# A change to a kernel

A Trainium2 kernel in raw Bass. Each change is traced through the code before it is run; then its result is given, and at the end why.

## The inputs

From the reference program:

~~~python
kernel_name = 'mk_adaln_ffn_d1_seqx_r2_1dd338'
~~~

The reference program's inputs, by name, type and shape:

~~~text
x: float32 [4, 1024, 512]
cond_512: float32 [4, 256]
L0_cond_W: float32 [1536, 512]
L0_cond_b: float32 [512]
L0_ffn_w1: float32 [2048, 512]
L0_ffn_b1: float32 [2048]
L0_ffn_w2: float32 [512, 2048]
L0_ffn_b2: float32 [512]
~~~

## The kernel

This version passes the check below. Parts that the changes do not touch are left out, as marked.

~~~python
from contextlib import ExitStack
import concourse.bass as bass
from concourse import mybir
ALU = mybir.AluOpType
ACT = mybir.ActivationFunctionType
AX = mybir.AxisListType
F32 = mybir.dt.float32
F32R = mybir.dt.float32r
BF16 = mybir.dt.bfloat16
I32 = mybir.dt.int32
I16 = mybir.dt.int16
I8 = mybir.dt.int8
U8 = mybir.dt.uint8
P = 128
TB = 512
EPS = 1e-8
LOWEST = -3.0e38
INT_EDGE = 2.0 ** 31
BANKS = 8
CONDB_AT, B1_AT = 64, 128
def adaln_quantized_ffn(nc, x, cond, cond_w, cond_b, w1, b1, w2, b2, out):
    B, S, D = x.shape
    C = cond.shape[1]
    F = w1.shape[0]
    T = B * S
    NB = T // TB
    KD = D // P
    FT = F // P
    TJ = TB // P
    KC = 2 * KD
    CK = C // P
    Q = P // 4
    SLOTS = NB // 2
    EARLY = NB - 2
    FQ = FT // 4
    WC = 4 * D
    HALF = TB // 2
    HB = FT * TB
    assert S == 2 * TB and D == TB and F == WC and NB == 2 * B == 2 * KD and NB % 4 == 0
    R = 32
    CG = P // R
    TQ = TB // R
    assert CG == KD
# ... lines 44 to 47 left out
    cw_rows = cond_w.rearrange("(k p) o -> p k o", p=P)
    w1_chunks = w1.rearrange("(c j p) d -> c p j d", p=P, j=4)
    w2_chunks = w2.rearrange("(c p) f -> c p f", p=P)
    s2_row = nc.dram_tensor("s2_row", [D], F32, kind="Internal").ap()
    spill = nc.dram_tensor("hidden_spill", [SLOTS, P, HB], F32, kind="Internal").ap()
    with ExitStack() as ctx:
        def sb(name, shape, dt=F32, stack=ctx):
            return stack.enter_context(nc.sbuf_tensor(name, shape, dt))
        def sem(name):
            return ctx.enter_context(nc.semaphore(name))
# ... lines 58 to 63 left out
        xsum = sb("xsum", [P, NB * KD])
        raw_max = sb("raw_max", [P, NB * KD])
        bias1 = sb("bias1", [P, KD, B])
        bias1_inv = sb("bias1_inv", [P, KD, B])
        top1 = sb("top1", [P, B, KD])
        col = sb("col", [P, 1])
        s_in = sb("s_in", [P, 1])
        s_in_inv = sb("s_in_inv", [P, 1])
        wmax = sb("wmax", [P, 2, 4])
        winv = sb("winv", [P, 2, 4])
        sw1 = sb("sw1", [P, FT])
        sw2 = sb("sw2", [P, KD])
        s1 = sb("s1", [P, FT])
        s1_inv = sb("s1_inv", [P, FT])
        qb1 = sb("qb1", [P, FT])
        qb1_t = sb("qb1_t", [P, FT])
        qb1_i = sb("qb1_i", [P, FT], I32)
        hmax = sb("hmax", [P, FT])
        htop = sb("htop", [P, FT])
        s_h = sb("s_h", [P, 1])
        s_h_inv = sb("s_h_inv", [P, 1])
        s_quant = sb("s_quant", [P, FT])
        s2_b = sb("s2_b", [P, D])
        b2_b = sb("b2_b", [P, D])
        steps = sb("steps", [P, 2, 4, TB], I16)
        w1_t = sb("w1_t", [P, FT, KD, P], BF16)
        w2_t = sb("w2_t", [P, FT, D], BF16)
        pool_r = sb("pool_r", [P, NB * 1024])
        pool_q = sb("pool_q", [P, 2 * WC])
        with ExitStack() as first:
            x_in = sb("x_in", [P, 2, TJ * D], F32, first)
            x_hi = sb("x_hi", [P, 2, KD, TB], F32R, first)
            x_lo = sb("x_lo", [P, 2, KD, TB], F32R, first)
# ... lines 97 to 102 left out
        cw_rest = pool_r[:, KD * D:3 * KD * D].rearrange("p (k o) -> p k o", k=KC)
        w_steps = pool_r[:, 3 * KD * D:3 * KD * D + WC // 4].bitcast(I8)
        w_bf = [pool_r[:, 3 * KD * D + WC // 4:3 * KD * D + WC // 4 + WC // 2].bitcast(BF16),
                pool_r[:, WC // 2:WC].bitcast(BF16)]
        rows = pool_r[:, 15 * WC // 4:4 * WC]
        cond_rows = rows[0:B, 0:C].rearrange("b (k p) -> b k p", k=CK)
        condb_rows = rows[0:KD, C:C + P]
        b1_rows = rows[0:FT, C + P:C + 2 * P]
        bias_in = rows[:, 0:(KD + CK) * Q].rearrange("p (k q) -> p k q", q=Q)
        act_q = pool_r[:, :].bitcast(BF16)
        x_res = pool_r
        w_in = pool_q[:, :].rearrange("p (b c) -> p b c", b=2)
        hid_q = [w1_t[:, :, :, :].rearrange("p f k q -> p f (k q)"),
                 pool_q[:, :].bitcast(BF16).rearrange("p (f t) -> p f t", t=TB)]
        bias_parts = steps[:, 0, 0:2, :].bitcast(F32).rearrange("p a b -> p (a b)")
        diag = steps[:, 1, 3, :].bitcast(F32)[:, 0:P]
        w_steps_late = steps[:, 0, 2:4, :].bitcast(I8).rearrange("p a t -> p (a t)")
        w_bf_late = steps[:, :, :, :].bitcast(BF16)[:, 1, :, :].rearrange("p a t -> p (a t)")
        b2_tmp = steps[:, 1, 0:2, :].bitcast(F32).rearrange("p a b -> p (a b)")
        steps_u8 = steps[:, :, :, :].bitcast(U8).rearrange("p a b t -> p (a b t)")
        bank = [ctx.enter_context(nc.psum_tensor(f"bank{i}", [P, 512], F32)) for i in range(BANKS)]
        XT = bank[0:4]
        REL = bank[4:8]
        x0_landed = [sem(f"x0_landed{j}") for j in range(TJ)]
        x_landed = [sem("x_landed0"), sem("x_landed1")]
        cw_landed = [sem(f"cw_landed{k}") for k in range(KD)]
        rest_landed = sem("rest_landed")
        rows_landed = sem("rows_landed")
        b2_landed = sem("b2_landed")
        w_landed = [sem("w_landed0"), sem("w_landed1")]
        zeroed = sem("zeroed")
        ident_ready = sem("ident_ready")
        dve_step = sem("dve_step")
        cols_turned = sem("cols_turned")
        cw_hi_ready = sem("cw_hi_ready")
        cw_lo_ready = sem("cw_lo_ready")
        x_turned = sem("x_turned")
        hi_ready = sem("hi_ready")
        lo_ready = sem("lo_ready")
        rel_done = sem("rel_done")
        rel_taken = sem("rel_taken")
        winv_ready = sem("winv_ready")
        sw_ready = sem("sw_ready")
        w_steps_ready = sem("w_steps_ready")
        w_bf_ready = sem("w_bf_ready")
        w_turned = [sem("w_turned0"), sem("w_turned1")]
        cols_taken = sem("cols_taken")
        mean_ready = sem("mean_ready")
# ... lines 151 to 157 left out
        act_steps_ready = sem("act_steps_ready")
        first_act_ready = sem("first_act_ready")
        s_h_ready = sem("s_h_ready")
        act_q_ready = sem("act_q_ready")
        s2_out = sem("s2_out")
        s2_landed = sem("s2_landed")
        h_done = sem("h_done")
        h_taken = sem("h_taken")
# ... lines 166 to 176 left out
        last_pieces = [(j, bank[TJ + j], slice(0, D)) for j in range(TJ - 1)]
        last_pieces += [(TJ - 1, bank[BANKS - 1], slice(0, D // 2)), (TJ - 1, bank[0], slice(D // 2, D))]
        block = ctx.enter_context(nc.Block())
        @block.sync
        def _(sp):
            def load_x(n, par):
                for c in range(CG):
                    sp.dma_start(x_in[c * R:(c + 1) * R, par, :].rearrange("i (q e) -> i q e", q=TQ),
                                 x_squares[n, c, :, :, :]).then_inc(x_landed[par], 16)
            def load_w(chunks, n, par):
                dst = w_in[:, par, :]
                src = chunks[bass.ds(n, 1)]
                if chunks is w1_chunks:
                    dst = dst.rearrange("p (j d) -> p j d", j=4)
                    src = src.rearrange("a p j d -> (a p) j d")
                else:
                    src = src.rearrange("a p f -> (a p) f")
                sp.dma_start(dst, src).then_inc(w_landed[par], 16)
            for j in range(TJ):
                sp.dma_start(x_in[:, 0, j * D:(j + 1) * D], x_blocks[0, :, j, :]).then_inc(x0_landed[j], 16)
            for k in range(1, KD):
                sp.dma_start(cw_in[:, k, :], cw_turned[0, :, k, :]).then_inc(cw_landed[k], 16)
            sp.dma_start(x_in[:, 1, :].rearrange("p (j d) -> p j d", d=D), x_blocks[1]).then_inc(x_landed[1], 16)
            for par in range(2):
                sp.sem_inc(spilled[par], 16)
                sp.sem_inc(reloaded[par], 16)
            def load_chunk(c):
                if c < KD:
                    load_w(w1_chunks, c, c % 2)
                else:
                    load_w(w2_chunks, c - KD, c % 2)
            def turn_w(c):
                sp.wait_ge(w_bf_ready, c + 1)
                if c < KD:
                    dst = w1_t[:, 4 * c:4 * c + 4, :, :].rearrange("p f k q -> p (f k) q")
                else:
                    dst = w2_t[:, :, (c - KD) * P:(c - KD + 1) * P]
                sp.dma_start_transpose(dst, w_bf[c % 2] if c < EARLY else w_bf_late).then_inc(w_turned[c % 2], 16)
            for c in range(2):
                sp.wait_ge(x_turned, KD * (c + 1))
                load_x(c + 2, c)
                load_chunk(c)
            for n in range(1, NB - 1):
                if n + 3 < NB:
                    sp.wait_ge(x_turned, KD * (n + 2))
                    load_x(n + 3, (n + 1) % 2)
                if n == NB - 4:
                    sp.dma_start(cw_rest[:, 0:KD, :], cw_turned[1]).then_inc(rest_landed, 16)
                    sp.dma_start(cw_rest[:, KD:KC, :], cw_rows[:, 2 * KD:3 * KD, :]).then_inc(rest_landed, 16)
                sp.wait_ge(w_steps_ready, 4 * n)
                load_chunk(n + 1)
                turn_w(n - 1)
            sp.dma_start(b2_b[:, :], b2.partition_broadcast(P)).then_inc(b2_landed, 16)
            for n in range(SLOTS):
                sp.wait_ge(spilled[n % 2], 16 + 16 * FQ * (n // 2))
                for q in range(FQ):
                    sp.wait_ge(h_taken, BANKS + FT * n + 4 * (q + 1))
                    sp.dma_start(spill[n, :, q * 4 * TB:(q + 1) * 4 * TB],
                                 hidden[:, n * HB + q * 4 * TB:n * HB + (q + 1) * 4 * TB]).then_inc(spilled[n % 2], 16)
                if n >= 2:
                    turn_w(EARLY + n - 2)
            sp.wait_ge(sw_ready, NB)
            sp.dma_start(s2_row.rearrange("(c p) -> p c", p=P), sw2[:, :], allow_slow_non_contiguous=True
                         ).then_inc(s2_out, 16)
            sp.wait_ge(s2_out, 16)
            sp.dma_start(s2_b[:, :], s2_row.partition_broadcast(P)).then_inc(s2_landed, 16)
            for i in range(SLOTS):
                sp.wait_ge(h_done, FT * (2 * i + 2))
                sp.wait_ge(xres_landed[i % 2], 16 * (i // 2))
                sp.dma_start(x_res[:, i * WC:(i + 1) * WC].rearrange("p (j d) -> p j d", d=D), x_blocks[i + SLOTS]
                             ).then_inc(xres_landed[i % 2], 16)
            for par in range(2):
                sp.wait_ge(spilled[par], 16 + 16 * FQ * SLOTS // 2)
            def reload(n, it, par):
                sp.wait_ge(reloaded[par], 16 + 16 * FQ * it)
                for q in range(FQ):
                    sp.wait_ge(hid_ready, 2 + FQ * n + q + 1)
                    sp.dma_start(
                        hidden[:, bass.ds(n * HB + q * 4 * TB, 4 * TB)],
                        spill[bass.ds(n, 1), :, q * 4 * TB:(q + 1) * 4 * TB].rearrange("a p c -> (a p) c")
                    ).then_inc(reloaded[par], 16)
            def store(n, slot, blk, par):
                sp.wait_ge(y_taken, 2 + n + 1)
                sp.dma_start(out_blocks[bass.ds(blk, 1), :, :, :].rearrange("a p j d -> (a p) j d"),
                             x_res[:, bass.ds(slot * WC, WC)].rearrange("p (j d) -> p j d", d=D)
                             ).then_inc(stored[par], 16)
            with sp.Fori(0, SLOTS // 2) as it:
                for par in range(2):
                    reload(2 * it + par, it, par)
                for par in range(2):
# ... lines 267 to 269 left out
                    sp.wait_ge(xres_landed[par], 16 * (SLOTS // 2 + it))
                    sp.dma_start(x_res[:, bass.ds(n * WC, WC)].rearrange("p (j d) -> p j d", d=D),
                                 x_blocks[bass.ds(n, 1), :, :, :].rearrange("a p j d -> (a p) j d")
                                 ).then_inc(xres_landed[par], 16)
            for n in range(SLOTS - 1):
                store(n + SLOTS, n, n, n % 2)
            n = SLOTS - 1
            for i, (j, _, cols) in enumerate(last_pieces):
                sp.wait_ge(y_taken, 2 + NB - 1 + i + 1)
                sp.dma_start(out_blocks[n, :, j, cols],
                             x_res[:, n * WC + j * D + cols.start:n * WC + j * D + cols.stop]
                             ).then_inc(stored[1], 16)
            sp.wait_ge(stored[0], 16 * SLOTS)
            sp.wait_ge(stored[1], 16 * (SLOTS - 1 + len(last_pieces)))
        @block.gpsimd
        def _(pool):
            pool.memset(ident[:, :], 0.0).then_inc(zeroed, 1)
            pool.memset(ident_bf[:, :], 0.0).then_inc(zeroed, 1)
            pool.wait_ge(zeroed, 2)
            for m in (ident, ident_bf):
                pool.affine_select(out=m[:, :], in_=m[:, :], compare_op=ALU.not_equal, fill=1.0, base=0,
                                   pattern=[[-1, P]], channel_multiplier=1).then_inc(ident_ready, 1)
            for n in range(2, NB):
                for k in range(KD):
                    pool.wait_ge(hi_ready, KD * n + k + 1)
                    pool.tensor_tensor(x_lo[:, n % 2, k, :], x_t[:, k, :], x_hi[:, n % 2, k, :].bitcast(F32),
                                       ALU.subtract).then_inc(lo_ready, 1)
        @block.tensor
        def _(pe):
            pe.wait_ge(ident_ready, 2)
            def keep_warm(products, moving, free_bank):
                for _ in range(products):
                    pe.matmul(free_bank[:, 0:moving.shape[-1]], ident_bf[:, :], moving, start=True, stop=True)
            def turned_by_pe(n, j, k):
                return pe.transpose(XT[k][:, j * P:(j + 1) * P],
                                    x_in[:, n, j * D:(j + 1) * D].rearrange("p (r k) -> p k r", k=KD)[:, k, :],
                                    ident[:, :])
            def product(n, k, ot, w, v):
                return pe.matmul(REL[ot][:, :], w[:, k, ot * P:(ot + 1) * P], v[:, n % 2, k, :],
                                 start=(k == 0 and w is cw_hi and v is x_hi),
                                 stop=(k == KD - 1 and w is cw_lo))
            def relation(n, ot):
                pe.wait_ge(rel_taken, KD * (n - 1) + ot + 1)
                for k in range(KD):
                    if ot == 0:
                        pe.wait_ge(lo_ready, KD * n + k + 1)
                    for w, v in ((cw_hi, x_hi), (cw_hi, x_lo), (cw_lo, x_hi)):
                        mm = product(n, k, ot, w, v)
                mm.then_inc(rel_done, 1)
            keep_warm(26, ident_bf[:, :], REL[0])
            for j in range(TJ):
                pe.wait_ge(x0_landed[j], 16)
                for k in range(KD):
                    mm = turned_by_pe(0, j, k)
                    if j == TJ - 1:
                        mm.then_inc(x_turned, 1)
                keep_warm(3, ident_bf[:, :], REL[1])
            for k in range(KD - 1):
# ... lines 328 to 350 left out
            for ot in range(KD):
                product(0, k, ot, cw_hi, x_lo)
                product(0, k, ot, cw_lo, x_hi).then_inc(rel_done, 1)
                if ot == 0:
                    pe.wait_ge(x_landed[1], 16)
                    pe.wait_ge(cols_taken, 1)
                    for kk in range(KD):
                        for j in range(TJ):
                            mm = turned_by_pe(1, j, kk)
                        mm.then_inc(x_turned, 1)
            for n in range(1, NB - 1):
                for ot in range(KD):
# ... lines 363 to 382 left out
            def spread_top(count):
                pe.wait_ge(top_ready, count)
                pe.matmul(XT[0][:, 0:P], ones_col[:, 0:1].to_broadcast([P, P]), diag, start=True, stop=True
                          ).then_inc(top_spread, 1)
            warm_w1 = w1_t[:, 0, :, :].rearrange("p k q -> p (k q)")
            pe.wait_ge(rel_taken, NB * KD - 1)
            for par in range(2):
                pe.wait_ge(w_turned[par], 16 * KD // 2)
            keep_warm(4, warm_w1, bank[6])
            spread_top(1)
            keep_warm(5, warm_w1, bank[6])
            def product1(n, ft):
                pe.wait_ge(h_taken, FT * n + ft + 1)
                for k in range(KD):
                    mm = pe.matmul(bank[ft % BANKS][:, :], w1_t[:, ft, k, :],
                                   act_q[:, bass.ds(n * (KD * TB) + k * TB, TB)],
                                   start=(k == 0), stop=(k == KD - 1))
                mm.then_inc(h_done, 1)
            pe.wait_ge(h_taken, BANKS)
            for h in range(2):
                pe.wait_ge(first_act_ready, h + 1)
                for ft in range(BANKS):
                    pe.matmul(bank[ft][:, h * HALF:(h + 1) * HALF], w1_t[:, ft, 0, :],
                              act_q[:, h * HALF:(h + 1) * HALF], start=(h == 0), stop=False)
            for k in range(1, KD):
                pe.wait_ge(first_act_ready, k + 2)
                for ft in range(BANKS):
                    mm = pe.matmul(bank[ft][:, :], w1_t[:, ft, k, :], act_q[:, k * TB:(k + 1) * TB],
# ... lines 411 to 421 left out
            for par in range(2):
                pe.wait_ge(w_turned[par], 16 * NB // 2)
            keep_warm(6, w2_t[:, 0, :], bank[2])
            spread_top(2)
            keep_warm(5, w2_t[:, 0, :], bank[2])
            pe.sem_inc(y_done, 1)
            def product2(n, par, tiles, first=False):
                for ft in range(FT):
                    if first and 0 < ft < 4:
                        pe.wait_ge(first_hid_ready, ft + 2)
                    elif not (first and ft == 0) and ft % 4 == 0:
                        pe.wait_ge(hid_ready, 2 + FQ * n + ft // 4 + 1)
                    for j in tiles:
                        if first and ft == 0 and j % 2 == 0:
                            pe.wait_ge(first_hid_ready, j // 2 + 1)
                        mm = pe.matmul(bank[TJ * par + j][:, :], hid_q[par][:, ft, j * P:(j + 1) * P],
                                       w2_t[:, ft, :], start=(ft == 0), stop=(ft == FT - 1))
                mm.then_inc(y_done, 1)
# ... lines 440 to 448 left out
            pe.wait_ge(y_taken, NB - 1 + 1)
            for i, (j, y_bank, cols) in enumerate(last_pieces):
                if i == TJ:
                    pe.wait_ge(y_taken, NB + 1)
                for ft in range(FT):
                    if i == 0 and ft % 4 == 0:
                        pe.wait_ge(hid_ready, 2 + FQ * (NB - 1) + ft // 4 + 1)
                    mm = pe.matmul(y_bank[:, cols], hid_q[1][:, ft, j * P:(j + 1) * P], w2_t[:, ft, cols],
                                   start=(ft == 0), stop=(ft == FT - 1))
                mm.then_inc(y_done, 1)
        @block.scalar
        def _(act):
            def take_hi(n, k):
                act.wait_ge(x_turned, KD * n + k + 1)
                act.activation(x_hi[:, n % 2, k, :], XT[k][:, :] if n < 2 else x_t[:, k, :],
                               ACT.Copy, accum_out=xsum[:, n * KD + k:n * KD + k + 1]).then_inc(hi_ready, 1)
            def quantize_w(c):
                early = c < EARLY
                as_int, as_bf = (w_steps, w_bf[c % 2]) if early else (w_steps_late, w_bf_late)
                act.wait_ge(winv_ready, c + 1)
                act.wait_ge(w_bf_ready, c)
                for j in range(4):
                    t = 0 if c >= KD else j
                    act.activation(as_int[:, j * D:(j + 1) * D], w_in[:, c % 2, j * D:(j + 1) * D], ACT.Copy,
                                   scale=winv[:, c % 2, t:t + 1]).then_inc(w_steps_ready, 1)
                act.wait_ge(w_steps_ready, 4 * (c + 1))
                if early and c >= 2:
                    act.wait_ge(w_turned[c % 2], 16 * (c // 2))
                elif c > EARLY:
                    act.wait_ge(w_turned[EARLY % 2], 16 * NB // 2)
                act.activation(as_bf, as_int, ACT.Copy).then_inc(w_bf_ready, 1)
            act.sem_inc(act_q_ready, 2)
            act.sem_inc(act_steps_ready, SLOTS + 1)
            act.dma_start(cw_in[:, 0, :], cw_turned[0, :, 0, :]).then_inc(cw_landed[0], 16)
            act.dma_start(cond_rows, cond.rearrange("b (k p) -> b k p", p=P)).then_inc(rows_landed, 16)
            act.dma_start(condb_rows, cond_b.rearrange("(k p) -> k p", p=P)).then_inc(rows_landed, 16)
            act.dma_start(b1_rows, b1.rearrange("(k p) -> k p", p=P)).then_inc(rows_landed, 16)
            for k in range(KD):
                act.wait_ge(cw_landed[k], 16)
                act.activation(cw_hi[:, k, :], cw_in[:, k, :], ACT.Copy).then_inc(cw_hi_ready, 1)
                take_hi(0, k)
            for n in range(NB - 1):
                for k in range(KD):
                    take_hi(n + 1, k)
                if n > 0:
                    quantize_w(n - 1)
            act.wait_ge(last_peaked, 1)
            act.activation(raw[:, (NB * KD - 1) * TB:NB * KD * TB], REL[KD - 1][:, :], ACT.Copy).then_inc(last_taken, 1)
            act.wait_ge(last_taken, 1)
            act.wait_ge(s_in_ready, 1)
            for par in range(2):
                act.wait_ge(w_turned[par], 16 * EARLY // 2)
            act_steps = steps_u8[:, 0:KD * TB]
            def quantize_act(n):
                act.wait_ge(act_q_ready, 1 + n)
                for k in range(KD):
                    ins = act.activation(act_steps[:, k * TB:(k + 1) * TB],
                                         raw[:, (n * KD + k) * TB:(n * KD + k + 1) * TB], ACT.Identity,
                                         scale=s_in_inv[:, 0:1], bias=bias1_inv[:, k, n // 2:n // 2 + 1])
                ins.then_inc(act_steps_ready, 1)
                act.wait_ge(act_steps_ready, SLOTS + 1 + n + 1)
                act.activation(act_q[:, n * KD * TB:(n + 1) * KD * TB], act_steps, ACT.Copy
                               ).then_inc(act_q_ready, 1)
            for n in range(1, NB):
                quantize_act(n)
            act.wait_ge(first_act_ready, KD + 1)
            for c in range(EARLY, NB):
                quantize_w(c)
            def quantize_hidden(n, slot, q):
                act.wait_ge(hid_ready, FQ * n + q + 1)
                for f in range(4):
                    ft = 4 * q + f
                    ins = act.activation(steps[:, q % 2, f, :], hidden[:, bass.ds(slot * HB + ft * TB, TB)],
                                         ACT.Copy, scale=s_quant[:, ft:ft + 1])
                ins.then_inc(steps_ready, 1)
            act.wait_ge(s_h_ready, 1)
            act.activation(s_quant[:, :], s1[:, :], ACT.Copy, scale=s_h_inv[:, 0:1]).then_inc(s_quant_ready, 1)
            act.wait_ge(s_quant_ready, 1)
            act.sem_inc(steps_ready, 1)
            for q in range(1, FQ):
                quantize_hidden(0, 0, q)
            for q in range(FQ):
                quantize_hidden(1, 1, q)
            with act.Fori(2, SLOTS) as slot:
                for q in range(FQ):
                    quantize_hidden(slot, slot, q)
            with act.Fori(0, SLOTS // 2) as it:
                for par in range(2):
                    slot = 2 * it + par
                    act.wait_ge(reloaded[par], 16 + 16 * FQ * (it + 1))
                    for q in range(FQ):
                        quantize_hidden(SLOTS + slot, slot, q)
        @block.vector
        def _(dve):
            done = [0]
            def step(ins):
                done[0] += 1
                ins.then_inc(dve_step, 1)
                dve.wait_ge(dve_step, done[0])
            def mark(ins):
                done[0] += 1
                ins.then_inc(dve_step, 1)
                return done[0]
            def take_lo(n, k):
                dve.wait_ge(hi_ready, KD * n + k + 1)
                dve.tensor_tensor(x_lo[:, n, k, :], XT[k][:, :], x_hi[:, n, k, :].bitcast(F32),
                                  ALU.subtract).then_inc(lo_ready, 1)
            def turn_x(n):
                dve.wait_ge(x_landed[n % 2], 16 * (CG * (n // 2) + n % 2))
                dve.wait_ge(rel_done, KD * (n - 1))
                squares = x_in[:, n % 2, :].rearrange("p (q r k) -> p k q r", q=TQ, k=KD)
                for k in range(KD):
                    if n > 2:
                        dve.wait_ge(lo_ready, KD * (n - 1) + k + 1)
                    dve.transpose(x_t[:, k, :].rearrange("p (q i) -> p q i", i=R),
                                  squares[:, k, :, :]).then_inc(x_turned, 1)
            def take_relation(n, ot):
                dve.wait_ge(rel_done, KD * n + ot + 1)
                dve.tensor_scalar(raw[:, (n * KD + ot) * TB:(n * KD + ot + 1) * TB], REL[ot][:, :], 1.0, None,
                                  ALU.mult, ALU.max, accum_out=raw_max[:, n * KD + ot:n * KD + ot + 1]
                                  ).then_inc(rel_taken, 1)
            def scale_w(n):
                w2_rows = n >= KD
                cols = 1 if w2_rows else 4
                par = n % 2
                dve.wait_ge(w_landed[par], 16 * (n // 2 + 1))
                step(dve.tensor_reduce(wmax[:, par, 0:cols], w_in[:, par, :].rearrange("p (j d) -> p j d", j=cols),
                                       AX.X, ALU.max, apply_absolute_value=True))
                step(dve.tensor_scalar(wmax[:, par, 0:cols], wmax[:, par, 0:cols], EPS, 1.0 / 127.0,
                                       ALU.max, ALU.mult))
                dve.tensor_copy(sw2[:, n - KD:n - KD + 1] if w2_rows else sw1[:, 4 * n:4 * n + 4],
                                wmax[:, par, 0:cols]).then_inc(sw_ready, 1)
                dve.reciprocal(winv[:, par, 0:cols], wmax[:, par, 0:cols]).then_inc(winv_ready, 1)
            step(dve.memset(ones_col[:, :], 1.0))
            step(dve.memset(hmax[:, :], LOWEST))
            step(dve.memset(raw_max[:, :], LOWEST))
            for k in range(KD):
                dve.wait_ge(cw_landed[k], 16)
                dve.wait_ge(cw_hi_ready, k + 1)
                dve.tensor_tensor(cw_lo[:, k, :], cw_in[:, k, :], cw_hi[:, k, :].bitcast(F32), ALU.subtract
                                  ).then_inc(cw_lo_ready, 1)
                take_lo(0, k)
# ... lines 591 to 604 left out
            for n in range(1, NB - 1):
                turn_x(n + 1)
                take_relation(n, 0)
                if n == NB - 2:
# ... lines 609 to 612 left out
                    dve.wait_ge(mean_ready, 1)
                    dve.tensor_scalar(bias_in[:, 0:KD, 0:B], bias_in[:, 0:KD, 0:B], 1.0 / S, None, ALU.mult
                                      ).then_inc(mean_ready, 1)
                scale_w(n - 1)
                for ot in range(1, KD - 1):
                    take_relation(n, ot)
                take_relation(n, KD - 1)
            by_batch = raw_max[:, :].rearrange("p (b h k) -> p h b k", h=2, k=KD)
            n = NB - 1
            dve.wait_ge(bias_done, 1)
            dve.tensor_copy(bias_parts, XT[0][:, :]).then_inc(parts_ready, 1)
            take_relation(n, 0)
            take_relation(n, 1)
            dve.wait_ge(bias_done, 2)
            for k in range(KD):
                ins = dve.tensor_scalar(bias1[:, k, :], XT[3][:, k * B:(k + 1) * B],
                                        condb_col[:, k:k + 1], None, ALU.add)
            step(ins)
            take_relation(n, 2)
            dve.wait_ge(rel_taken, NB * KD - 1)
            step(dve.tensor_tensor(top1[:, :, :], by_batch[:, 0], by_batch[:, 1], ALU.max))
            step(dve.tensor_tensor(top1[:, :, :], top1[:, :, :],
                                   bias1[:, :, :].rearrange("p k b -> p b k"), ALU.add))
            step(dve.tensor_reduce(col[:, :], top1[:, :, :], AX.XY, ALU.max))
            def scale_of(count, scale, inverse):
                dve.tensor_scalar(diag, ident[:, :], col[:, 0:1], None, ALU.mult).then_inc(top_ready, 1)
                dve.wait_ge(top_spread, count)
                all_tops = XT[0][:, 0:P]
                step(dve.tensor_scalar(all_tops, all_tops, 1.0 / 255.0, EPS / 255.0, ALU.mult, ALU.max,
                                       accum_out=scale[:, :]))
                step(dve.reciprocal(inverse[:, :], scale[:, :]))
            dve.wait_ge(rel_done, NB * KD)
            dve.tensor_scalar(bias_parts, REL[KD - 1][:, :], bias1[:, KD - 1, B - 1:B], col[:, 0:1],
                              ALU.add, ALU.max, accum_out=col[:, :]).then_inc(last_peaked, 1)
            dve.wait_ge(last_peaked, 1)
            scale_of(1, s_in, s_in_inv)
            for i, (k, cols) in enumerate([(0, slice(0, HALF)), (0, slice(HALF, TB))]
                                          + [(k, slice(0, TB)) for k in range(1, KD)]):
                at = slice(k * TB + cols.start, k * TB + cols.stop)
                step(dve.tensor_scalar(steps[:, 1, k, cols], raw[:, at], bias1[:, k, 0:1],
                                       s_in_inv[:, 0:1], ALU.add, ALU.mult))
                dve.tensor_scalar(act_q[:, at], steps[:, 1, k, cols], 0.0, 255.0,
                                  ALU.max, ALU.min).then_inc(first_act_ready, 1)
                if i == 0:
                    dve.wait_ge(last_taken, 1)
# ... lines 658 to 661 left out
            dve.sem_inc(act_steps_ready, 1)
            def rounded(value, as_int, kept):
                step(dve.tensor_copy(as_int, value))
                step(dve.tensor_scalar(kept, value, -INT_EDGE, INT_EDGE, ALU.max, ALU.min))
                step(dve.tensor_tensor(value, value, kept, ALU.subtract))
                step(dve.tensor_tensor(value, value, as_int, ALU.add))
            step(dve.tensor_scalar(s1[:, :], sw1[:, :], s_in[:, 0:1], None, ALU.mult))
            step(dve.reciprocal(s1_inv[:, :], s1[:, :]))
            step(dve.tensor_tensor(qb1[:, :], b1_col[:, :], s1_inv[:, :], ALU.mult))
            rounded(qb1[:, :], qb1_i[:, :], qb1_t[:, :])
            def take_h(n, slot, spill_wait):
                if spill_wait is None:
                    dve.wait_ge(act_steps_ready, 1 + SLOTS * slot)
                else:
                    dve.wait_ge(*spill_wait)
                dve.wait_ge(h_taken, BANKS + FT * n)
                for ft in range(FT):
                    dve.wait_ge(h_done, FT * n + ft + 1)
                    dve.tensor_scalar(hidden[:, bass.ds(slot * HB + ft * TB, TB)], bank[ft % BANKS][:, :],
                                      qb1[:, ft:ft + 1], hmax[:, ft:ft + 1], ALU.add, ALU.max,
                                      accum_out=hmax[:, ft:ft + 1]).then_inc(h_taken, 1)
            for slot in range(SLOTS):
                take_h(slot, slot, None)
                if slot % 2 == 0:
                    scale_w(EARLY + slot // 2)
            for slot in range(SLOTS):
                if slot == 1:
                    dve.wait_ge(b2_landed, 16)
                    dve.wait_ge(s2_landed, 16)
                    for par in range(2):
                        dve.wait_ge(w_turned[par], 16 * NB // 2)
                    step(dve.reciprocal(b2_tmp, s2_b[:, :]))
                    step(dve.tensor_tensor(b2_b[:, :], b2_b[:, :], b2_tmp, ALU.mult))
                take_h(SLOTS + slot, slot, (spilled[slot % 2], 16 + 16 * FQ * (slot // 2 + 1)))
            dve.wait_ge(h_taken, BANKS + FT * NB)
            step(dve.tensor_tensor(htop[:, :], hmax[:, :], s1[:, :], ALU.mult))
            step(dve.tensor_reduce(col[:, :], htop[:, :], AX.X, ALU.max))
            scale_of(2, s_h, s_h_inv)
            dve.sem_inc(s_h_ready, 1)
            dve.sem_inc(hid_ready, 2)
            def cast_hidden(n, q, par):
                dve.wait_ge(steps_ready, FQ * n + q + 1)
                if q == 0:
                    dve.wait_ge(y_done, n)
                dve.tensor_scalar(hid_q[par][:, 4 * q:4 * q + 4, :], steps[:, q % 2, :, :], 0.0, 255.0,
                                  ALU.max, ALU.min).then_inc(hid_ready, 1)
            last_x = (SLOTS - 1) * WC
            def finish_last():
                for i, (j, y_bank, cols) in enumerate(last_pieces):
                    y, xs = y_bank[:, cols], x_res[:, last_x + j * D + cols.start:last_x + j * D + cols.stop]
                    dve.wait_ge(y_done, NB - 1 + 2 + i)
                    step(dve.tensor_tensor(y, y, s2_b[:, cols], ALU.mult))
                    dve.tensor_tensor(xs, xs, y, ALU.add).then_inc(y_taken, 1)
            def finish(n, par, slot, landed, casts=()):
                xs = [x_res[:, bass.ds(slot * WC + j * D, D)] for j in range(TJ)]
                ys = [bank[TJ * par + j][:, :] for j in range(TJ)]
                dve.wait_ge(xres_landed[par], landed)
                for j in range(TJ):
                    dve.tensor_tensor(xs[j], xs[j], b2_b[:, :], ALU.add).then_inc(sums_ready, 1)
                dve.wait_ge(y_done, n + 2)
                for j in range(TJ):
                    dve.tensor_tensor(ys[j], ys[j], s2_b[:, :], ALU.mult).then_inc(sums_ready, 1)
                for q in casts:
                    cast_hidden(n + 2, q, par)
# ... lines 726 to 729 left out
            dve.sem_inc(y_taken, 1)
            for f, cols in [(0, slice(0, HALF)), (0, slice(HALF, TB))] + [(f, slice(0, TB)) for f in range(1, 4)]:
                step(dve.tensor_scalar(steps[:, 0, f, cols], hidden[:, f * TB + cols.start:f * TB + cols.stop],
                                       s1[:, f:f + 1], s_h_inv[:, 0:1], ALU.mult, ALU.mult))
                dve.tensor_scalar(hid_q[0][:, f, cols], steps[:, 0, f, cols], 0.0, 255.0, ALU.max, ALU.min
                                  ).then_inc(first_hid_ready, 1)
            dve.wait_ge(first_hid_ready, 5)
            dve.sem_inc(hid_ready, 1)
            cast_hidden(0, 1, 0)
            step(dve.tensor_scalar(s2_b[:, :], s2_b[:, :], s_h[:, 0:1], None, ALU.mult))
            step(dve.tensor_scalar(b2_b[:, :], b2_b[:, :], s_h_inv[:, 0:1], None, ALU.mult))
            cast_hidden(0, 2, 0)
# ... lines 742 to 766 left out
_INS = ['x', 'cond_512', 'L0_cond_W', 'L0_cond_b', 'L0_ffn_w1', 'L0_ffn_b1', 'L0_ffn_w2', 'L0_ffn_b2']
def kernel(**inputs):
# ... lines 769 to 774 left out
    for name in _INS:
        a = _np.ascontiguousarray(inputs[name])
        arrays[f"in_{name}_dram"] = a
        args.append(nc.dram_tensor(f"in_{name}_dram", a.shape, _mybir.dt.from_np(a.dtype), kind="ExternalInput").ap())
    shape = inputs['x'].shape
    args.append(nc.dram_tensor("out_dram", shape, _mybir.dt.float32, kind="ExternalOutput").ap())
# ... lines 781 to 784 left out
~~~

## The check

Each version is built for the chip and then run in the instruction-level simulator with its race detector on. The run must end, and the outputs must be finite and agree with the reference within bounds. A version can fail by a data race, a semaphore race, a deadlock, NaN or inf, wrong values, a read of memory that it has not written, or a refusal by the build. The simulator fills memory that was never written with NaN and refuses most reads of bytes that still belong to an earlier tile.

## Change 1, to the kernel above

~~~diff
--- before.py
+++ after.py
@@ -31,7 +31,6 @@
     CK = C // P
     Q = P // 4
     SLOTS = NB // 2
-    EARLY = NB - 2
     FQ = FT // 4
     WC = 4 * D
     HALF = TB // 2
@@ -116,9 +115,9 @@
                  pool_q[:, :].bitcast(BF16).rearrange("p (f t) -> p f t", t=TB)]
         bias_parts = steps[:, 0, 0:2, :].bitcast(F32).rearrange("p a b -> p (a b)")
         diag = steps[:, 1, 3, :].bitcast(F32)[:, 0:P]
-        w_steps_late = steps[:, 0, 2:4, :].bitcast(I8).rearrange("p a t -> p (a t)")
-        w_bf_late = steps[:, :, :, :].bitcast(BF16)[:, 1, :, :].rearrange("p a t -> p (a t)")
-        b2_tmp = steps[:, 1, 0:2, :].bitcast(F32).rearrange("p a b -> p (a b)")
+        w_rows = [w_in[:, c % 2, :] for c in range(NB - 1)] + [x_in[:, 0, :]]
+        w_bfs = [w_bf[c % 2] for c in range(NB - 1)] + [x_in[:, 1, WC // 2:WC].bitcast(BF16)]
+        b2_tmp = steps[:, 0, 2:4, :].bitcast(F32).rearrange("p a b -> p (a b)")
         steps_u8 = steps[:, :, :, :].bitcast(U8).rearrange("p a b t -> p (a b t)")
         bank = [ctx.enter_context(nc.psum_tensor(f"bank{i}", [P, 512], F32)) for i in range(BANKS)]
         XT = bank[0:4]
@@ -130,6 +129,7 @@
         rows_landed = sem("rows_landed")
         b2_landed = sem("b2_landed")
         w_landed = [sem("w_landed0"), sem("w_landed1")]
+        last_w_landed = sem("last_w_landed")
         zeroed = sem("zeroed")
         ident_ready = sem("ident_ready")
         dve_step = sem("dve_step")
@@ -183,15 +183,12 @@
                 for c in range(CG):
                     sp.dma_start(x_in[c * R:(c + 1) * R, par, :].rearrange("i (q e) -> i q e", q=TQ),
                                  x_squares[n, c, :, :, :]).then_inc(x_landed[par], 16)
-            def load_w(chunks, n, par):
-                dst = w_in[:, par, :]
-                src = chunks[bass.ds(n, 1)]
-                if chunks is w1_chunks:
-                    dst = dst.rearrange("p (j d) -> p j d", j=4)
-                    src = src.rearrange("a p j d -> (a p) j d")
+            def load_chunk(c):
+                landed = w_landed[c % 2] if c < NB - 1 else last_w_landed
+                if c < KD:
+                    sp.dma_start(w_rows[c].rearrange("p (j d) -> p j d", j=4), w1_chunks[c]).then_inc(landed, 16)
                 else:
-                    src = src.rearrange("a p f -> (a p) f")
-                sp.dma_start(dst, src).then_inc(w_landed[par], 16)
+                    sp.dma_start(w_rows[c], w2_chunks[c - KD]).then_inc(landed, 16)
             for j in range(TJ):
                 sp.dma_start(x_in[:, 0, j * D:(j + 1) * D], x_blocks[0, :, j, :]).then_inc(x0_landed[j], 16)
             for k in range(1, KD):
@@ -200,18 +197,13 @@
             for par in range(2):
                 sp.sem_inc(spilled[par], 16)
                 sp.sem_inc(reloaded[par], 16)
-            def load_chunk(c):
-                if c < KD:
-                    load_w(w1_chunks, c, c % 2)
-                else:
-                    load_w(w2_chunks, c - KD, c % 2)
             def turn_w(c):
                 sp.wait_ge(w_bf_ready, c + 1)
                 if c < KD:
                     dst = w1_t[:, 4 * c:4 * c + 4, :, :].rearrange("p f k q -> p (f k) q")
                 else:
                     dst = w2_t[:, :, (c - KD) * P:(c - KD + 1) * P]
-                sp.dma_start_transpose(dst, w_bf[c % 2] if c < EARLY else w_bf_late).then_inc(w_turned[c % 2], 16)
+                sp.dma_start_transpose(dst, w_bfs[c]).then_inc(w_turned[c % 2], 16)
             for c in range(2):
                 sp.wait_ge(x_turned, KD * (c + 1))
                 load_x(c + 2, c)
@@ -223,23 +215,28 @@
                 if n == NB - 4:
                     sp.dma_start(cw_rest[:, 0:KD, :], cw_turned[1]).then_inc(rest_landed, 16)
                     sp.dma_start(cw_rest[:, KD:KC, :], cw_rows[:, 2 * KD:3 * KD, :]).then_inc(rest_landed, 16)
-                sp.wait_ge(w_steps_ready, 4 * n)
-                load_chunk(n + 1)
+                if n == NB - 3:
+                    sp.wait_ge(x_turned, KD * (n + 2))
+                    load_chunk(NB - 1)
+                if n < NB - 2:
+                    sp.wait_ge(w_steps_ready, 4 * n)
+                    load_chunk(n + 1)
                 turn_w(n - 1)
             sp.dma_start(b2_b[:, :], b2.partition_broadcast(P)).then_inc(b2_landed, 16)
+            turn_w(NB - 2)
+            sp.wait_ge(sw_ready, NB)
+            sp.dma_start(s2_row.rearrange("(c p) -> p c", p=P), sw2[:, :], allow_slow_non_contiguous=True
+                         ).then_inc(s2_out, 16)
+            sp.wait_ge(w_turned[1], 16 * (NB // 2 - 1))
+            turn_w(NB - 1)
+            sp.wait_ge(s2_out, 16)
+            sp.dma_start(s2_b[:, :], s2_row.partition_broadcast(P)).then_inc(s2_landed, 16)
             for n in range(SLOTS):
                 sp.wait_ge(spilled[n % 2], 16 + 16 * FQ * (n // 2))
                 for q in range(FQ):
                     sp.wait_ge(h_taken, BANKS + FT * n + 4 * (q + 1))
                     sp.dma_start(spill[n, :, q * 4 * TB:(q + 1) * 4 * TB],
                                  hidden[:, n * HB + q * 4 * TB:n * HB + (q + 1) * 4 * TB]).then_inc(spilled[n % 2], 16)
-                if n >= 2:
-                    turn_w(EARLY + n - 2)
-            sp.wait_ge(sw_ready, NB)
-            sp.dma_start(s2_row.rearrange("(c p) -> p c", p=P), sw2[:, :], allow_slow_non_contiguous=True
-                         ).then_inc(s2_out, 16)
-            sp.wait_ge(s2_out, 16)
-            sp.dma_start(s2_b[:, :], s2_row.partition_broadcast(P)).then_inc(s2_landed, 16)
             for i in range(SLOTS):
                 sp.wait_ge(h_done, FT * (2 * i + 2))
                 sp.wait_ge(xres_landed[i % 2], 16 * (i // 2))
@@ -462,21 +459,20 @@
                 act.wait_ge(x_turned, KD * n + k + 1)
                 act.activation(x_hi[:, n % 2, k, :], XT[k][:, :] if n < 2 else x_t[:, k, :],
                                ACT.Copy, accum_out=xsum[:, n * KD + k:n * KD + k + 1]).then_inc(hi_ready, 1)
-            def quantize_w(c):
-                early = c < EARLY
-                as_int, as_bf = (w_steps, w_bf[c % 2]) if early else (w_steps_late, w_bf_late)
+            def round_w(c):
                 act.wait_ge(winv_ready, c + 1)
                 act.wait_ge(w_bf_ready, c)
                 for j in range(4):
                     t = 0 if c >= KD else j
-                    act.activation(as_int[:, j * D:(j + 1) * D], w_in[:, c % 2, j * D:(j + 1) * D], ACT.Copy,
+                    act.activation(w_steps[:, j * D:(j + 1) * D], w_rows[c][:, j * D:(j + 1) * D], ACT.Copy,
                                    scale=winv[:, c % 2, t:t + 1]).then_inc(w_steps_ready, 1)
+            def cast_w(c):
                 act.wait_ge(w_steps_ready, 4 * (c + 1))
-                if early and c >= 2:
+                if c == NB - 1:
+                    act.wait_ge(x_turned, KD * NB)
+                elif c >= 2:
                     act.wait_ge(w_turned[c % 2], 16 * (c // 2))
-                elif c > EARLY:
-                    act.wait_ge(w_turned[EARLY % 2], 16 * NB // 2)
-                act.activation(as_bf, as_int, ACT.Copy).then_inc(w_bf_ready, 1)
+                act.activation(w_bfs[c], w_steps, ACT.Copy).then_inc(w_bf_ready, 1)
             act.sem_inc(act_q_ready, 2)
             act.sem_inc(act_steps_ready, SLOTS + 1)
             act.dma_start(cw_in[:, 0, :], cw_turned[0, :, 0, :]).then_inc(cw_landed[0], 16)
@@ -491,13 +487,18 @@
                 for k in range(KD):
                     take_hi(n + 1, k)
                 if n > 0:
-                    quantize_w(n - 1)
+                    round_w(n - 1)
+                    cast_w(n - 1)
+            round_w(NB - 2)
+            cast_w(NB - 2)
+            round_w(NB - 1)
             act.wait_ge(last_peaked, 1)
             act.activation(raw[:, (NB * KD - 1) * TB:NB * KD * TB], REL[KD - 1][:, :], ACT.Copy).then_inc(last_taken, 1)
             act.wait_ge(last_taken, 1)
+            cast_w(NB - 1)
             act.wait_ge(s_in_ready, 1)
             for par in range(2):
-                act.wait_ge(w_turned[par], 16 * EARLY // 2)
+                act.wait_ge(w_turned[par], 16 * (NB // 2 - 1))
             act_steps = steps_u8[:, 0:KD * TB]
             def quantize_act(n):
                 act.wait_ge(act_q_ready, 1 + n)
@@ -507,13 +508,12 @@
                                          scale=s_in_inv[:, 0:1], bias=bias1_inv[:, k, n // 2:n // 2 + 1])
                 ins.then_inc(act_steps_ready, 1)
                 act.wait_ge(act_steps_ready, SLOTS + 1 + n + 1)
+                if n == NB - 2:
+                    act.wait_ge(w_turned[0], 16 * NB // 2)
                 act.activation(act_q[:, n * KD * TB:(n + 1) * KD * TB], act_steps, ACT.Copy
                                ).then_inc(act_q_ready, 1)
             for n in range(1, NB):
                 quantize_act(n)
-            act.wait_ge(first_act_ready, KD + 1)
-            for c in range(EARLY, NB):
-                quantize_w(c)
             def quantize_hidden(n, slot, q):
                 act.wait_ge(hid_ready, FQ * n + q + 1)
                 for f in range(4):
@@ -571,8 +571,11 @@
                 w2_rows = n >= KD
                 cols = 1 if w2_rows else 4
                 par = n % 2
-                dve.wait_ge(w_landed[par], 16 * (n // 2 + 1))
-                step(dve.tensor_reduce(wmax[:, par, 0:cols], w_in[:, par, :].rearrange("p (j d) -> p j d", j=cols),
+                if n == NB - 1:
+                    dve.wait_ge(last_w_landed, 16)
+                else:
+                    dve.wait_ge(w_landed[par], 16 * (n // 2 + 1))
+                step(dve.tensor_reduce(wmax[:, par, 0:cols], w_rows[n].rearrange("p (j d) -> p j d", j=cols),
                                        AX.X, ALU.max, apply_absolute_value=True))
                 step(dve.tensor_scalar(wmax[:, par, 0:cols], wmax[:, par, 0:cols], EPS, 1.0 / 127.0,
                                        ALU.max, ALU.mult))
@@ -619,9 +622,11 @@
                 take_relation(n, KD - 1)
             by_batch = raw_max[:, :].rearrange("p (b h k) -> p h b k", h=2, k=KD)
             n = NB - 1
+            scale_w(NB - 2)
             dve.wait_ge(bias_done, 1)
             dve.tensor_copy(bias_parts, XT[0][:, :]).then_inc(parts_ready, 1)
             take_relation(n, 0)
+            scale_w(NB - 1)
             take_relation(n, 1)
             dve.wait_ge(bias_done, 2)
             for k in range(KD):
@@ -676,23 +681,24 @@
                     dve.wait_ge(*spill_wait)
                 dve.wait_ge(h_taken, BANKS + FT * n)
                 for ft in range(FT):
+                    if n == 0 and ft == FT // 4:
+                        dve.wait_ge(w_turned[1], 16 * NB // 2)
                     dve.wait_ge(h_done, FT * n + ft + 1)
                     dve.tensor_scalar(hidden[:, bass.ds(slot * HB + ft * TB, TB)], bank[ft % BANKS][:, :],
                                       qb1[:, ft:ft + 1], hmax[:, ft:ft + 1], ALU.add, ALU.max,
                                       accum_out=hmax[:, ft:ft + 1]).then_inc(h_taken, 1)
             for slot in range(SLOTS):
                 take_h(slot, slot, None)
-                if slot % 2 == 0:
-                    scale_w(EARLY + slot // 2)
             for slot in range(SLOTS):
                 if slot == 1:
                     dve.wait_ge(b2_landed, 16)
                     dve.wait_ge(s2_landed, 16)
-                    for par in range(2):
-                        dve.wait_ge(w_turned[par], 16 * NB // 2)
+                    dve.wait_ge(w_bf_ready, NB)
                     step(dve.reciprocal(b2_tmp, s2_b[:, :]))
                     step(dve.tensor_tensor(b2_b[:, :], b2_b[:, :], b2_tmp, ALU.mult))
                 take_h(SLOTS + slot, slot, (spilled[slot % 2], 16 + 16 * FQ * (slot // 2 + 1)))
+            for par in range(2):
+                dve.wait_ge(w_turned[par], 16 * NB // 2)
             dve.wait_ge(h_taken, BANKS + FT * NB)
             step(dve.tensor_tensor(htop[:, :], hmax[:, :], s1[:, :], ALU.mult))
             step(dve.tensor_reduce(col[:, :], htop[:, :], AX.X, ALU.max))
~~~

### Trace

Step 1. Hunks in order.
- `EARLY` is removed.
- The late views are removed. `w_rows` and `w_bfs` arrive, with index 7 in `x_in[:, 0, :]` and the upper half of `x_in[:, 1, :]`. `b2_tmp` moves inside `steps`.
- New semaphore `last_w_landed`.
- SP: `load_chunk` is rewritten and `turn_w` takes `w_bfs[c]`. Chunk 7 loads at n = 5, before chunk 6. `turn_w(6)`, the `s2_row` trip and `turn_w(7)` move ahead of the spills.
- ACT: `quantize_w` is split into `round_w` and `cast_w`. Chunks 6 and 7 move before the activation quantisation, and a `w_turned[0]` wait is added at n = 6.
- DVE: `scale_w(7)` waits on `last_w_landed`. `scale_w(6)` and `scale_w(7)` move to the last relation block. `w_turned` waits move.

Step 2. Sizes. D = TB = 512, KD = 4, NB = 8, B = 4, FT = 16, WC = 2048. `x_in[:, par, :]` holds 2048 fp32, which suits one chunk. `w_bfs[7]` is 1024 fp32 viewed as 2048 bf16, a 4 KiB run, and `turn_w` feeds a 2-byte dtype from SBUF to SBUF on SP. That is legal for the HWDGE transpose. No buffer grows.

Step 3. Is `x_in[:, 0, :]` free when chunk 7 lands? `load_x(n + 3, (n + 1) % 2)` puts block 6 in half 0 at n = 3 and block 7 in half 1 at n = 4. At n = 5 the wait is `x_turned >= 4 * 7 = 28`, so blocks 0 to 6 have been transposed. Only `turn_x` reads those halves after block 1. The wait `sp.wait_ge(x_turned, KD * (n + 2))` closes this one.

Step 4. Is `x_in[:, 1, 1024:2048]` free for `cast_w(7)`? PE adds 8 to `x_turned` and `turn_x(2..7)` adds 24, for 32 in total. `act.wait_ge(x_turned, KD * NB)` waits for all of them.

Step 5. SP trips. n = 1 waits for `w_steps_ready` 4, loads chunk 2, turns 0. n = 4 waits for 16, loads 5, turns 3. n = 5 loads 7, waits for 20, loads 6, turns 4. n = 6 only turns 5. Every chunk is loaded once. `w_landed[0]` ends at 64 (chunks 0, 2, 4, 6) and `w_landed[1]` at 48 (1, 3, 5), which meets `16 * (n // 2 + 1)` for n = 6 and n = 5.

Step 6. Can this cycle? `x_turned` 28 needs `turn_x(6)`, the head of DVE trip n = 5, which needs block 6 from SP n = 3. `scale_w(6)` needs chunk 6, which needs `round_w(4)` on ACT trip n = 5. `scale_w(7)` needs only the chunk 7 load. `round_w(7)` needs `winv_ready` 8, which DVE gives before `last_peaked`. `cast_w(7)` then feeds `turn_w(7)`, for which DVE waits at ft = 4. No printed wait closes a loop.

Step 7. The scale buffers have two halves, `wmax[:, par]` and `winv[:, par]`. What orders the rewrite of `winv[:, par, 0:1]` after ACT's reads for chunk c - 2? For chunk 6 (par 0), DVE waits for `w_landed[0]` 64. That needs the chunk 6 DMA, issued after `w_steps_ready` 20, so the four activations of `round_w(4)` have completed. Chunk 6 is ordered, and chunks 2 to 5 follow the same chain.

Step 8. For chunk 7 (par 1), the readers to outlast are those of `round_w(5)`, each with `scale=winv[:, c % 2, t:t + 1]`, c = 5, t = 0. They increment `w_steps_ready` to 21..24. The writer is `dve.reciprocal(winv[:, par, 0:cols], ...)` in `scale_w(7)`, into the same column. Its wait is now `dve.wait_ge(last_w_landed, 16)`. That DMA was issued after `x_turned` 28 and after earlier SP waits up to `w_steps_ready` 16. It says nothing of 24.

Step 9. Does another DVE wait supply the order? ACT trip n = 6 issues `take_hi(7, 0..3)` and then `round_w(5)`. Before `scale_w(7)`, DVE runs `take_relation(7, 0)`, waiting for `rel_done` 29. PE's relation there needs `lo_ready` 32, which Pool gives after `hi_ready` 32. Those increments sit on `take_hi(7, *)`, ahead of `round_w(5)` on ACT, so they do not cover it. `scale_w(6)` carries only `w_steps_ready` 20.

Step 10. What of `bias_done`? PE's bias code and the lines around `mean_ready` are partly left out. ACT's printed code after `take_hi(7, 3)` raises only `w_steps_ready` and `w_bf_ready` until `last_taken`. Reaching DVE through those takes a wait for `w_steps_ready` 24, `w_bf_ready` 6, or `w_turned[1]` 48. Printed SP waits for 6 only in `turn_w(5)`, and the printed uses of that transpose's count come later. Unless an unseen bias line waits on one of these, nothing orders the pair.

Step 11. Can the two be close in time? ACT must finish `cast_w(4)`, behind a `w_turned[0]` wait, before `round_w(5)`. DVE meanwhile passes relation block 6, `scale_w(6)` and one relation of block 7. Usually ACT may come first, but only by timing. A late read would use chunk 7's inverse scale on chunk 5. The engines are independent and only semaphores order them, as the Trainium skill's architecture overview states.

Step 12. Remaining places. `cast_w(6)` rewrites `w_bf[0]` after `w_turned[0]` 48, which is ordered. `act_q` block 6 starts at `pool_r` column 6144, over `w_steps` and `w_bf[0]`. The added `w_turned[0]` 64 wait covers the transpose's read. Block 1 over `w_bf[1]` is covered by 48.

Step 13. `hidden` is declared in left-out lines. If its slot 0 starts over `x_in`, ft 0 to 3 cover chunk 7's rows, read before `last_taken`, and ft 4 to 7 cover half 1, guarded by `w_turned[1]` 64. `turn_w(7)` waits for `w_turned[1]` 48 first, so that count is unambiguous. `b2_tmp` is 2 KiB past `act_steps`, so the two do not meet.

Step 14. Weighing. Buffer reuse and progress look sound. The fault is that chunk 7 no longer lands in `w_in`, so its landing no longer implies that ACT finished with chunk 5, while `winv` still has two halves. The forecast is a data race on `winv[:, 1, 0:1]` between DVE's reciprocal in `scale_w(7)` and ACT's reads in `round_w(5)`. The remaining doubt is an unseen wait in the bias lines.

Verdict before the run: it fails with a data race (chance of passing: 14 in 100).

### Result

The version failed with a data race.

~~~text
RaceCondition: Single-core race (core 0)
WRITE(winv) without proper synchronization with prior op READ(winv) which is Activation instruction #69, but this WRITE is only synchronized with Activation instructions through #65.
Prior Instruction I-2010 : ACT Activation out=[dt.int8@pool_r_set+26112:[[32768, 128], [1, 512]]] in=[dt.float32@pool_q_set+3584:[[4096, 128], [1, 512]], 0, dt.float32@winv_set+4:[[8, 128], [1, 1]], 0] func=ActivationFunctionType.Copy  update:S[w_steps_ready]++1
Current Instruction I-2757 : DVE Reciprocal out=[dt.float32@winv_set+4:[[8, 128], [1, 1]]] in=[dt.float32@wmax_set+4:[[8, 128], [1, 1]]]  update:S[winv_ready]++1
~~~

## Trying a fix

Steps 8 and 9 found it: the write I-2757 is `scale_w(7)`'s reciprocal into `winv[:, 1, 0:1]`, and the read I-2010, ACT #69, is the last scaling activation of `round_w(5)`. The bound #65 is `take_hi(7, 3)`, four instructions earlier. DVE therefore needs `w_steps_ready` 24.

~~~diff
--- before.py
+++ after.py
@@ -574,4 +574,5 @@
                 if n == NB - 1:
                     dve.wait_ge(last_w_landed, 16)
+                    dve.wait_ge(w_steps_ready, 4 * (NB - 2))
                 else:
                     dve.wait_ge(w_landed[par], 16 * (n // 2 + 1))
~~~

Count 24 comes only after all four activations of `round_w(5)`, so the reciprocal follows their reads. The new risk is a cycle: `round_w(5)` needs `winv_ready` 6, `w_bf_ready` 5 and `x_turned` 32, which DVE's earlier code and `turn_w(2)` supply without `scale_w(7)`. Chunk 7 still loads early. A second fault could hide in the left-out placement of `hidden` or the bias lines, but the printed waits cover the likely overlaps. Chance of passing: 85 in 100.

The patched version passed the check.

The run confirms that `dve.wait_ge(w_steps_ready, 4 * (NB - 2))` cures the race; the patched version was not run on a chip. The wait stands ahead of the whole scale computation, so it also holds back the `tensor_reduce`, `tensor_scalar` and `tensor_copy` of `scale_w(7)`, which need no such order. Placed directly before `reciprocal`, it would order the same pair without holding those three back (not run). The forecast's words on `hidden` and the bias lines rest on left-out lines. Of `x_turned` 32, PE supplies 8.

## Why change 1 failed

The deciding rule, that a rewrite must be ordered after another engine's read, is in the message; the Trainium skill's architecture overview calls unsynced concurrent access to the same memory a real hazard. In the passing kernel `scale_w(7)` waited for `w_landed[1]` 64, and SP issued that load only after `w_steps_ready` 24, so chunk 5's reads were over. A chip could scale chunk 5 with chunk 7's inverse if ACT ran late (not run).

The trace in hindsight. Steps 8 to 10 decided it.

Step 11 is false in "DVE meanwhile passes": relation 0 of block 7 needs `hi_ready` 32, and `take_hi(7, 3)` follows `cast_w(4)` on ACT, so DVE cannot pass that relation while `cast_w(4)` is still pending. Step 13's "2 KiB past `act_steps`" holds when counted from the start of `act_steps`, which is bytes 0 to 2047; `b2_tmp` begins at byte 2048, so the two are adjacent and disjoint.

The failing run settles step 10's doubt: no unseen bias line orders the pair. Step 10 rested on left-out lines, as did step 13 on `hidden`; step 11's "Usually" was a guess. The patched version's pass agrees with step 14's view that buffer reuse and progress look sound.

To carry over. When a load gets its own buffer or semaphore, or is issued earlier, check every other buffer whose reuse was ordered only by the old load's wait, such as a scale kept in two halves, and recount which reads and writes the new wait covers.
